# A change to a kernel

A Trainium2 kernel in raw Bass. Each change is traced through the code before it is run; then its result is given, and at the end why.

## The inputs

The reference program's inputs, by name, type and shape:

~~~text
L0_attn_x: float32 [4, 1024, 128]
L0_attn_Wq: float32 [128, 128]
L0_attn_bq: float32 [128]
L0_attn_Wk: float32 [128, 128]
L0_attn_bk: float32 [128]
L0_attn_Wv: float32 [128, 128]
L0_attn_bv: float32 [128]
L0_attn_Wo: float32 [128, 128]
L0_attn_bo: float32 [128]
L0_ffn_ew: float32 [6, 3]
L0_ffn_act_w: float32 [6]
L0_ffn_We: float32 [20, 128, 128]
L0_ffn_be: float32 [20, 128]
L0_ffn_Wq: float32 [6, 128, 128]
L0_ffn_Wk: float32 [6, 128, 128]
L0_ffn_Wv: float32 [6, 128, 128]
L0_ffn_Wo: float32 [6, 128, 128]
L0_ffn_ln_g: float32 [128]
L0_ffn_ln_b: float32 [128]
~~~

## The kernel

This version passes the check below. Parts that the changes do not touch are left out, as marked.

~~~python
from contextlib import ExitStack
import concourse.bass as bass
from concourse import mybir
F32 = mybir.dt.float32
BF16 = mybir.dt.bfloat16
ALU = mybir.AluOpType
ACT = mybir.ActivationFunctionType
AX = mybir.AxisListType
D = 128
B = 4
S = 1024
NODES = 6
MAX_PREV = 5
HEADS = 8
DH = 16
TERMS = 6
KR = TERMS * DH
KM = KR + 3
GROUP = 4
NB = S // 128
ATTN_STEPS = 2 * B
STEPS = ATTN_STEPS + NODES * B
SLOTS = 32
# ... lines 24 to 30 left out
def has_proj(g):
    return 0 <= g + 2 < STEPS
# ... lines 33 to 92 left out
G0 = -2
# ... lines 94 to 104 left out
def wait(eng, sem, v):
    if not isinstance(v, int) or v > 0:
        eng.wait_ge(sem, v)
LOOPS = [(1, 4), (9, 10)]
def iterations(eng, body, first=G0, last=STEPS):
    g = first
    while g <= last:
        loop = next((l for l in LOOPS if l[0] == g), None)
        if loop:
            with eng.Fori(0, loop[1]) as pair:
                body(g, pair)
                body(g + 1, pair)
            g += 2 * loop[1]
        else:
            body(g, None)
            g += 1
def edges():
    first = 0
# ... lines 123 to 128 left out
def preln_attention_cell(nc, x, Wq, bq, Wk, bk, Wv, bv, Wo, bo, ew, act_w, We, be, fWq, fWk, fWv, fWo, ln_g, ln_b, out):
    EDGES = edges()
    A_COLS = 3 * D + 3
    O_COLS = 2 * D + 1
    SETS = 2 + NODES
    def dram(name, shape, dt=F32):
        return nc.dram_tensor(name, shape, dt).ap()
    set_a = dram("set_a", [SETS, D, A_COLS])
    set_v = dram("set_v", [SETS, D, D])
    set_o = dram("set_o", [SETS, D, O_COLS])
    xt = dram("xt", [4 + 4 * NODES, D, S])
    resid = dram("resid", [2 * STEPS, D, S])
# ... lines 141 to 146 left out
    with ExitStack() as ctx:
# ... lines 148 to 153 left out
        k_aug = sb("k_aug", [128, 2, HEADS, S], BF16)
        q_aug = sb("q_aug", [128, 2, HEADS, S], BF16)
        probs = sb("probs", [128, PRING, GROUP, 512])
        v_sb = sb("v_sb", [128, 2, NB, HEADS, 32])
# ... lines 158 to 163 left out
        q1 = sb("q1", [128, S])
        k32 = sb("k32", [128, S])
        q32 = sb("q32", [128, S])
# ... lines 167 to 173 left out
        ctx_t = sb("ctx_t", [128, 2, 2, S])
        den = sb("den", [128, 2 * GROUP * S // 128])
        rden = sb("rden", [128, 2 * GROUP * S // 128])
        rden_b = sb("rden_b", [128, 2, S])
        res_sb = sb("res_sb", [128, S])
        node_t = sb("node_t", [128, S])
        xtok = sb("xtok", [128, NB, D])
        xhat = sb("xhat", [128, NB, D])
        stats = sb("stats", [128, NB, 6])
        mv = sb("mv", [128, NB, 2])
        var = sb("var", [128, NB])
        rest_t = sb("rest_t", [128, S])
        sd = sb("sd", [128, NB])
        rstd = sb("rstd", [128, NB])
        ident = sb("ident", [128, 128])
        identb = sb("identb", [128, 128], BF16)
        gain = sb("gain", [128, D])
        shift = sb("shift", [128, D])
        sc = psum("sc", [128, 3, 512])
        ring = psum("ring", [128, 2, 2, 512])
        acc = psum("acc", [128, 512])
# ... lines 195 to 207 stand in the diff
        ew_b = prep[:, 896:896 + 3 * NODES]
        aw_b = prep[:, 920:920 + NODES]
        be_c = prep[:, 928:928 + 20]
        be_rows = prep[0:20, 2688:2688 + D]
        bes = prep[:, 950:950 + 2 * NODES]
        vb = prep[:, 964:964 + NODES]
        bvo = prep[:, 972:974]
        bo_col = prep[:, 974:975]
# ... lines 216 to 222 stand in the diff
            mrow_dram mrow_loaded0 mrow_loaded1 parts_stored aug_loaded0 aug_loaded1
            den_stored den_loaded rden_done rden_stored rden_loaded ctx_done ctx_step q1_stored node_stored loaded x1_loaded
            tok_stored tok_step var_ready sd_done rstd_done xhat_done xt_stored final_step final_stored""".split()
        s = {n: sem(n) for n in names}
        ring_free = [s["ring_free0"], s["ring_free1"]]
# ... lines 228 to 230 left out
        def ring_use(g, use):
            at = ring_uses(g).index(use)
            return at, (TOTAL[g]["ring"] + at) % 2
        def claim(pe, g, pair, use):
            at, r = ring_use(g, use)
# ... lines 236 to 239 left out
            wait(pe, ring_free[r], v)
            return ring[:, r]
        def filled(eng, g, pair, use):
            at, r = ring_use(g, use)
            eng.wait_ge(s["ring_full"], value("ring", g, pair, at + 1))
            return ring[:, r], ring_free[r]
        def evacuated(eng, g, pair, use):
            at, r = ring_use(g, use)
            v = (TOTAL[g]["ring"] + at) // 2 + 1
            if pair is not None:
                v = v + (TOTAL[g + 2]["ring"] - TOTAL[g]["ring"]) // 2 * pair
            eng.wait_ge(ring_free[r], v)
            if eng.engine == mybir.EngineType.SP and pair is not None:
                eng.sem_inc(s["sp_tick"], 1)
        def evacuated_before(eng, g, pair):
            n = TOTAL[g]["ring"] - 1
            v = n // 2 + 1
            if pair is not None:
                v = v + (TOTAL[g + 2]["ring"] - TOTAL[g]["ring"]) // 2 * pair
# ... lines 259 to 317 stand in the diff
                    eng.sem_inc(s["sp_tick"], 1)
            def weight_set(step):
                if isinstance(step, int):
                    return step % 2 if step < ATTN_STEPS else 2 + (step - ATTN_STEPS) // B
                return (step - ATTN_STEPS) // B + 2
# ... lines 323 to 332 left out
            def loads_for(g, pair):
                if has_proj(g):
                    st = g + 2 if pair is None else pair * 2 + (g + 2)
                    sp.dma_start(xk[:, :], xt[source(st, "k")]).then_inc(s["loaded"], 16)
                    sp.dma_start(xq[:, :], xt[source(st, "q")]).then_inc(s["loaded"], 16)
                    sp.dma_start(w_a[:, :], set_a[weight_set(st)]).then_inc(s["loaded"], 16)
                if has_max(g):
                    st = g + 1 if pair is None else pair * 2 + (g + 1)
                    sp.dma_start(xv[:, :], xt[source(st, "v")]).then_inc(s["loaded"], 16)
                    sp.dma_start(w_v[:, :], set_v[weight_set(st)]).then_inc(s["loaded"], 16)
                if has_out(g):
                    st = g - 1 if pair is None else pair * 2 + (g - 1)
                    sp.dma_start(w_o[:, :], set_o[weight_set(st)]).then_inc(s["loaded"], 16)
                    at = st if g - 1 < ATTN_STEPS else st + STEPS
                    sp.dma_start(res_sb[:, :], resid[at]).then_inc(s["loaded"], 16)
            def aug_loads(g, hg):
                par = g % 2
                heads = slice(GROUP * hg, GROUP * hg + GROUP)
                src_k = parts_k[par][:, heads].rearrange("a h d t -> a d h t")
                src_q = parts_q[par][:, heads].rearrange("a h d t -> a d h t")
                for t, (pk, pq) in enumerate([(0, 0), (0, 1), (0, 2), (1, 0), (1, 1), (2, 0)]):
                    sp.dma_start(k_aug[DH * t:DH * t + DH, par, heads, :], src_k[pk]).then_inc(aug_loaded[hg], 16)
                    sp.dma_start(q_aug[DH * t:DH * t + DH, par, heads, :], src_q[pq]).then_inc(aug_loaded[hg], 16)
# ... lines 356 to 364 left out
            def body(g, pair):
                par = g % 2
# ... lines 367 to 379 left out
                if has_out(g):
# ... lines 381 to 383 left out
                    for j in range(GROUP):
                        src = rdens.rearrange("(g h) t -> h g t", g=2)[j:j + 1]
                        sp.dma_start(rden_b[32 * j:32 * j + 32, :, :], src.broadcast_to([32, 2, S])).then_inc(s["rden_loaded"], 16)
                if has_proj(g):
                    st = g + 2 if pair is None else pair * 2 + (g + 2)
                    evacuated(sp, g, pair, ("q1", 0))
                    sp.dma_start(resid[st + STEPS], q1[:, :]).then_inc(s["q1_stored"], 16)
                    hold(sp, s["k_split"], value("proj", g, pair, 1))
                    sp.dma_start(parts_k[par].rearrange("a h d t -> (h d) a t"), ksp[:, :, :]).then_inc(s["parts_stored"], 16)
                    hold(sp, s["q_split"], value("proj", g, pair, 1))
                    sp.dma_start(parts_q[par].rearrange("a h d t -> (h d) a t"), qsp[:, :, :]).then_inc(s["parts_stored"], 16)
                if has_out(g):
                    evacuated(sp, g, pair, ("out", 0))
                    st = g - 1 if pair is None else pair * 2 + (g - 1)
                    if tail(g) == "":
                        if g - 1 < ATTN_STEPS:
                            sp.dma_start(resid[st + 1], node_t[:, :]).then_inc(s["node_stored"], 16)
                        else:
                            sp.dma_start(xt[st], node_t[:, :]).then_inc(s["node_stored"], 16)
# ... lines 403 to 409 left out
                if tail(g):
                    b = (g - 1) // 2 if pair is None else pair + (g - 1) // 2
                    if tail(g) == "mid":
                        evacuated(sp, g, pair, ("t1", 0))
                        sp.dma_start(x1_tok[b], xtok[:, :, :]).then_inc(s["tok_stored"], 16)
                        evacuated(sp, g, pair, ("t2", 0))
                        sp.dma_start(xt[b + 4], rest2).then_inc(s["xt_stored"], 16)
# ... lines 417 to 422 stand in the diff
                        evacuated(sp, g, pair, ("q", 0))
                        hold(sp, s["q1_stored"], value("proj", g, pair, 16, 16))
                    if has_max(g):
                        evacuated(sp, g, pair, ("v", 0))
                    if has_out(g):
                        evacuated(sp, g, pair, ("out", 0))
                    if has_out(g) and tail(g) == "":
                        hold(sp, s["node_stored"], node_value(g, pair))
                    if tail(g) == "mid":
# ... lines 432 to 438 stand in the diff
            def node_value(g, pair):
                n = sum(1 for i in range(G0, g + 1) if has_out(i) and tail(i) == "")
                if pair is None:
                    return 16 * n
                per = sum(1 for i in (g + 1, g + 2) if has_out(i) and tail(i) == "")
                return 16 * n + 16 * per * pair
            rest2 = rest_t[:, :]
            res_tok = rest_t[:, :].rearrange("p (k d) -> p k d", k=NB)
            loads_for(G0, None)
            for g in range(G0, LOOPS[1][0]):
                body(g, None)
            iterations(sp, body, LOOPS[1][0])
            hold(sp, s["final_stored"], 16 * B)
            hold(sp, s["node_stored"], node_value(STEPS, None))
# ... lines 453 to 514 stand in the diff
                    last = pe.matmul(region[:, half, :], w, src[:, 512 * half:512 * half + 512], start=True, stop=True)
                last.then_inc(s["ring_full"], 1)
            def chore(g, pair, use):
                kind, hg = use
                if kind == "k":
# ... lines 520 to 550 left out
                else:
# ... lines 552 to 556 left out
                    for k in range(NB):
                        src = node_t[:, 128 * k:128 * k + 128] if kind == "t1" else xhat[:, k, :]
                        last = pe.transpose(region[:, k // 4, 128 * (k % 4):128 * (k % 4) + 128], src, ident[:, :])
                    last.then_inc(s["ring_full"], 1)
            def score(g, pair, n, j):
                i = 4 * n + j
                before = i - 2 if i >= 3 else (-1, 0, -2)[i]
                wait(pe, s["exp_done"], value("scores", g, pair, before))
                hg, qh, kc = n // 16, n // 8 % 2, n % 8
                h = GROUP * hg + j
                pe.matmul(sc[:, i % 3, :], k_aug[0:KM, g % 2, h, 128 * kc:128 * kc + 128],
                          q_aug[0:KM, g % 2, h, 512 * qh:512 * qh + 512], start=True, stop=True).then_inc(s["scores_ready"], 1)
            def max_scores(g, pair, u):
                hg, qb, h = u // 32, u % 32 // 4, u // 32 * GROUP + u % 4
                region = claim(pe, g, pair, ("max", u))
                par = (g + 1) % 2
# ... lines 573 to 576 left out
            def pv(g, pair, t):
                par, t_in = (g % 2, t) if t >= 0 else ((g - 1) % 2, t + SLOTS)
                hg, kc = t_in // 16, t_in % 8
                pe.wait_ge(s["exp_done"], value("scores", g, pair, 4 * (t + 1)))
                if kc == 0:
                    wait(pe, s["acc_free"], value("acc", g, pair, t_in // 8 + has_out(g)))
# ... lines 583 to 586 left out
            def body(g, pair):
                for n in range(SLOTS):
                    for use in chores(g, n):
                        chore(g, pair, use)
                    if has_max(g) and n % 16 == 0:
                        pe.wait_ge(aug_loaded[n // 16], aug_value(g, pair))
                    if has_b(g) and n % 16 == 0:
                        pe.wait_ge(mrow_loaded[n // 16], mrow_value(g, pair))
                    for half in range(2):
                        if has_b(g):
                            score(g, pair, n, 2 * half)
                            score(g, pair, n, 2 * half + 1)
                        if has_max(g):
                            max_scores(g, pair, 2 * n + half)
                    for t in pv_slots(g, n):
                        pv(g, pair, t)
            def aug_value(g, pair):
                v = 16 * 2 * TERMS * (g + 2)
# ... lines 605 to 618 stand in the diff
                    region, free = filled(act, g, pair, use)
                    wait(act, s["k_split"], value("proj", g, pair))
                    act.activation(k32[:, :], flat(region), ACT.Identity, bias=w_a[:, 3 * D + 2:3 * D + 3]).then_inc(free, 1)
                elif kind == "q1":
                    region, free = filled(act, g, pair, use)
                    if g > G0:
                        act.wait_ge(s["q1_stored"], value("proj", g, pair, 0, 16))
                    act.activation(q1[:, :], flat(region), ACT.Identity, bias=w_a[:, 3 * D:3 * D + 1]).then_inc(free, 1)
                elif kind == "q":
                    region, free = filled(act, g, pair, use)
                    wait(act, s["q_split"], value("proj", g, pair))
                    act.activation(q32[:, :], flat(region), ACT.Identity, bias=w_a[:, 3 * D + 1:3 * D + 2]).then_inc(free, 1)
                elif kind == "v":
# ... lines 632 to 634 left out
                    act.activation(v_sb[:, (g + 1) % 2].rearrange("p k h e -> p (k h) e")[:, :, 0:DH],
                                   flat(region).rearrange("p (a e) -> p a e", e=DH), ACT.Copy).then_inc(free, 1)
                elif kind == "mrow":
                    region, free = filled(act, g, pair, use)
                    wait(act, s["mrow_dram"], value("mrow", g, pair, (0 if hg else int(has_b(g))) * 16 - 16, 16))
                    act.activation(mrow_sb[:, hg, :], flat(region)[0:3 * GROUP, :], ACT.Copy).then_inc(free, 1)
                elif kind == "t2":
                    region, free = filled(act, g, pair, use)
                    act.activation(rest_t[:, :], flat(region), ACT.Copy).then_inc(free, 1)
            def body(g, pair):
                for n in range(SLOTS):
                    for use in chores(g, n):
                        chore(g, pair, use)
                    if n == AT_DEN and has_out(g):
                        context(g, pair, (g - 1) % 2, 3, 2, 0)
                    if n in (10, 18, 26) and has_b(g):
                        q = n // 8 - 1
                        context(g, pair, g % 2, q, 8 * (q + 1) + 2 * has_out(g), q + has_out(g))
                    if has_b(g):
                        if n >= PRING or has_out(g):
                            act.wait_ge(s["pv_done"], value("pv", g, pair, n - PRING + 1 + 2 * has_out(g)))
                        for j in range(GROUP):
                            i = 4 * n + j
                            act.wait_ge(s["scores_ready"], value("scores", g, pair, i + 1))
                            act.activation(probs[:, n % PRING, j, :], sc[:, i % 3, :], ACT.Exp).then_inc(s["exp_done"], 1)
                    if tail(g) and n == AT_T1 + 6:
                        act.wait_ge(s["var_ready"], value("tail", g, pair, B + 1))
                        act.activation(sd[:, :], var[:, :], ACT.Sqrt).then_inc(s["sd_done"], 1)
            def context(g, pair, par, q, pvs, nth):
# ... lines 664 to 670 stand in the diff
            pool.wait_ge(s["prep_id"], 1)
            pool.affine_select(out=ident[:, :], in_=ident[:, :], compare_op=ALU.not_equal, fill=1.0, base=0,
                               pattern=[[-1, 128]], channel_multiplier=1).then_inc(s["prep_id"], 1)
# ... lines 674 to 685 stand in the diff
                pool.wait_ge(step, first + 1)
                pool.tensor_tensor(tmp, src, parts[0], ALU.subtract).then_inc(step, 1)
                pool.wait_ge(step, first + 2)
                pool.sem_inc(s["pool_tick"], 1)
                pool.tensor_copy(parts[1], tmp).then_inc(step, 1)
                pool.wait_ge(step, first + 3)
                pool.tensor_tensor(parts[2], tmp, parts[1], ALU.subtract).then_inc(done, 1)
            def m_split(g, pair, hg, nth):
                if hg:
                    evacuated_before(pool, g, pair)
                else:
# ... lines 697 to 703 stand in the diff
                part = ctx_t[:, (g - 1) % 2, :, :]
                pool.tensor_tensor(part, part, rden_b[:, :, :], ALU.mult).then_inc(s["ctx_done"], 1)
            def body(g, pair):
                if has_b(g):
                    m_split(g, pair, 1, 0)
                if has_proj(g):
                    for use, src, parts, step, done in (("k", k32, ksp, "k_step", "k_split"), ("q", q32, qsp, "q_step", "q_split")):
                        evacuated(pool, g, pair, (use, 0))
                        if g > G0:
                            pool.wait_ge(s["parts_stored"], value("proj", g, pair, 0, 32))
                        if use == "q":
                            pool.wait_ge(s["k_split"], value("proj", g, pair, 1))
                            if has_out(g):
                                pool.wait_ge(s["ctx_done"], value("out", g, pair, 1))
                        split(src[:, :], [parts[:, a, :] for a in range(3)], rest[:, :], s[step],
                              value("proj", g, pair, 0, 3), s[done])
                        if use == "k" and has_out(g):
                            context(g, pair)
                elif has_out(g):
# ... lines 723 to 770 stand in the diff
                    for c, edge in enumerate(EDGES):
                        for w, dst in ((1, bes[:, 2 * c:2 * c + 1]), (2, bes[:, 2 * c + 1:2 * c + 2]),
                                       (0, st_a[:, 2 + c, 3 * D:3 * D + 1])):
                            e = edge[w]
                            last = dve.tensor_scalar(dst, out1[:, e:e + 1], ew_b[:, 3 * c + w:3 * c + w + 1], None, ALU.mult)
                elif kind == "wt":
                    for h in range(2):
                        src = out1[:, 64 * h:64 * h + 64].rearrange("p (a e) -> p a e", e=8)
                        if i == 2:
                            dst = st_v[:, h, :]
                        else:
                            dst = st_a[:, h, D * (1 + i):D * (2 + i)]
# ... lines 783 to 791 left out
                elif kind == "bo":
                    dve.wait_ge(s["prep_step"], 2)
# ... lines 794 to 800 left out
                elif kind == "wkk":
                    last = dve.tensor_copy(st_a[:, 2 + i, 2 * D:3 * D], out1)
                elif kind == "wvv":
                    last = dve.tensor_copy(st_v[:, 2 + i, :], out1)
                elif kind == "cols":
                    dve.tensor_copy(st_a[:, 2 + i, 3 * D + 2:3 * D + 3], out1[:, 0:1])
                    last = dve.tensor_copy(vb[:, i:i + 1], out1[:, 1:2])
# ... lines 808 to 819 stand in the diff
                    region, free = filled(dve, g, pair, ("t1", 0))
                    dve.tensor_copy(xtok[:, :, :].rearrange("p k d -> p (k d)"), flat(region)).then_inc(free, 1)
                elif 1 <= k0 <= 4:
                    if k0 == 1:
                        evacuated(dve, g, pair, ("t1", 0))
# ... lines 825 to 828 left out
                elif k0 == 5:
                    dve.wait_ge(s["tok_step"], value("tail", g, pair, 1, 2))
                    dve.sem_inc(s["dve_tick"], 1)
# ... lines 832 to 837 left out
                elif k0 == 8:
                    dve.wait_ge(s["sd_done"], value("tail", g, pair, B + 1))
                    dve.reciprocal(rstd[:, :], sd[:, :]).then_inc(s["rstd_done"], 1)
                    dve.wait_ge(s["rstd_done"], value("tail", g, pair, 1))
                    if tail(g) == "last":
                        wait(dve, s["final_stored"], value("last", g, pair, 0, 16))
# ... lines 844 to 846 left out
                elif k0 == 10 and tail(g) == "last":
                    dve.wait_ge(s["xhat_done"], value("tail", g, pair, 1))
                    dve.tensor_tensor(xhat[:, :, :], xhat[:, :, :], gain[:, :].rearrange("p (o d) -> p o d", o=1).broadcast_to([128, NB, D]),
                                      ALU.mult).then_inc(s["final_step"], 1)
# ... lines 851 to 857 left out
            def body(g, pair):
                for n in range(SLOTS):
                    if n == AT_OUT and has_out(g):
                        region, free = filled(dve, g, pair, ("out", 0))
                        dve.scalar_tensor_tensor(node_t[:, :], flat(region), w_o[:, 2 * D:2 * D + 1], res_sb[:, :],
                                                 ALU.mult, ALU.add).then_inc(free, 1)
                    if n == AT_RDEN and has_out(g):
                        dve.wait_ge(s["den_loaded"], value("out", g, pair, 16, 16))
                        dve.reciprocal(rden[:, :], den[:, :]).then_inc(s["rden_done"], 1)
                    if tail(g):
                        tail_part(g, pair, n)
                    if has_max(g):
                        for u in (2 * n, 2 * n + 1):
                            region, free = filled(dve, g, pair, ("max", u))
                            dve.tensor_reduce(mx[:, u // 32, u % 32 // 4, u % 4:u % 4 + 1], region, AX.XY, ALU.max).then_inc(free, 1)
# ... lines 873 to 890 left out
~~~

## The check

Each version is built for the chip and then run in the instruction-level simulator with its race detector on. The run must end, and the outputs must be finite and agree with the reference within bounds. A version can fail by a data race, a semaphore race, a deadlock, NaN or inf, wrong values, a read of memory that it has not written, or a refusal by the build. The simulator fills memory that was never written with NaN and refuses most reads of bytes that still belong to an earlier tile.

## Change 1, to the kernel above

~~~diff
--- before.py
+++ after.py
@@ -195,13 +195,14 @@
         raw = probs[:, :, :, :].rearrange("p a b c -> p (a b c)")[:, 0:(4 + 7 * NODES) * D].rearrange(
             "p (m d) -> p m d", d=D)
         prep = v_sb[:, :, :, :, :].rearrange("p a b c d -> p (a b c d)")
-        st_a = q_aug[:, 0, :, :].rearrange("p a b -> p (a b)").bitcast(F32)[:, 0:SETS * A_COLS].rearrange(
-            "p (s c) -> p s c", s=SETS)
-        st_v = q_aug[:, 1, 0:2, :].rearrange("p a b -> p (a b)").bitcast(F32).rearrange("p (s c) -> p s c", s=SETS)
-        st_o = q_aug[:, 1, 2:4, :].rearrange("p a b -> p (a b)").bitcast(F32)[:, 0:2 * O_COLS].rearrange(
-            "p (s c) -> p s c", s=2)
-        st_z = q_aug[:, 1, 4:8, :].rearrange("p a b -> p (a b)").bitcast(F32)[:, 0:NODES * O_COLS].rearrange(
-            "p (s c) -> p s c", s=NODES)
+        half_q = q_aug[:, 1, :, :].rearrange("p a b -> p (a b)").bitcast(F32)
+        half_k = k_aug[:, 1, :, :].rearrange("p a b -> p (a b)").bitcast(F32)
+        st_a = half_q[:, 0:SETS * A_COLS].rearrange("p (s c) -> p s c", s=SETS)
+        st_o = half_q[:, SETS * A_COLS:SETS * A_COLS + 2 * O_COLS].rearrange("p (s c) -> p s c", s=2)
+        st_v = half_k[:, 0:SETS * D].rearrange("p (s c) -> p s c", s=SETS)
+        st_z = half_k[:, SETS * D:SETS * D + NODES * O_COLS].rearrange("p (s c) -> p s c", s=NODES)
+        x_in = [ctx_t[:, b // 2, b % 2, :].rearrange("p (k d) -> p k d", k=NB) for b in range(B)]
+        x_out = [rden_b[:, 0, :], rden_b[:, 1, :], node_t[:, :], rest_t[:, :]]
         ones_col = prep[:, 2561:2562]
         wek_t, wev_t, wo_t = prep[:, 0:D], prep[:, D:2 * D], prep[:, 2 * D:3 * D]
         wo_c = prep[:, 3 * D:7 * D].rearrange("p (t j e) -> p t j e", t=4, j=4)
@@ -216,7 +217,7 @@
         rows = prep[0:1, 1024:1024 + NODES * D]
         brow = prep[0:1, 2048:2048 + 4 * D].rearrange("p (w h c) -> p w h c", w=2, h=2)
         one = prep[0:1, 2560:2561]
-        names = """prep_in prep_jobs prep_evac prep_made prep_stored prep_zero prep_ones prep_zeroed prep_cleared
+        names = """prep_in1 prep_in2 prep_x_stored prep_ln prep_jobs prep_evac prep_made prep_stored prep_zero prep_ones prep_zeroed prep_cleared
             prep_id prep_x prep_norm prep_step ones_set consts
             scores_ready exp_done pv_done acc_ready acc_free ring_full ring_free0 ring_free1
             k_split q_split m_split k_step q_step m_step pool_tick dve_tick sp_tick
@@ -259,59 +260,72 @@
             eng.wait_ge(ring_free[n % 2], v)
         def flat(region):
             return region.rearrange("p a b -> p (a b)")
-        JOBS = [("be", 0)] + [("wt", w) for w in range(3)] + [("bcol", 0), ("wo_t", 0), ("bo", 0)] + [("wo_c", t) for t in range(4)]
+        JOBS = [("wt", w) for w in range(3)] + [("bcol", 0), ("x_t", 0), ("xhat_t", 0)]
+        FIRST_JOBS = len(JOBS)
+        JOBS += [("x_t", 1), ("xhat_t", 1), ("wo_t", 0), ("bo", 0)] + [("wo_c", t) for t in range(4)] + [("be", 0)]
         JOBS += [(kind, c) for c in range(NODES) for kind in ("wek_t", "wev_t", "wkk", "wvv", "cols", "row")]
-        JOBS += [(kind, b) for b in range(B) for kind in ("x_t", "xhat_t")]
+        JOBS += [(kind, b) for b in (2, 3) for kind in ("x_t", "xhat_t")]
         job_at = {j: n for n, j in enumerate(JOBS)}
-        N_PREP_IN = 4 + 7 * NODES + 7 + 4
-        N_STORED = 2 * B + 3 + 3 * NODES
+        N_IN1 = 3 + 4
+        N_IN2 = 7 + 7 * NODES + 1
+        N_STORED1 = 4
+        N_STORED = 2 * B + 2 + 3 + 3 * NODES
         @block.sync
         def _(sp):
-            n_in = 0
-            def load(dst, src):
-                nonlocal n_in
-                sp.dma_start(dst, src).then_inc(s["prep_in"], 16)
-                n_in += 1
-            for n, w in enumerate((Wq, Wk, Wv, Wo)):
-                load(raw[:, n, :], w)
+            def load(dst, src, part):
+                sp.dma_start(dst, src).then_inc(s[f"prep_in{part}"], 16)
+            def x_store(b, what):
+                sp.wait_ge(s["prep_evac"], job_at[what, b] + 1)
+                dst, m = (resid[2 * b], 2 * b) if what == "x_t" else (xt[b], 2 * b + 1)
+                sp.dma_start(dst, x_out[m % 4]).then_inc(s["prep_x_stored"], 16)
+            for b in range(B):
+                sp.dma_start(x_in[b], x[b].rearrange("(k p) d -> p k d", p=128)).then_inc(s["prep_x"], 16)
+                if b == 0:
+                    for n, w in enumerate((Wq, Wk, Wv)):
+                        load(raw[:, n, :], w, 1)
+                    sp.wait_ge(s["prep_zero"], 1)
+                    for w, bias in enumerate((bq, bk)):
+                        for h in range(2):
+                            load(brow[:, w, h, :].rearrange("p (a e) -> p a e", e=DH)[:, :, 0:8],
+                                 bias[64 * h:64 * h + 64].rearrange("(o a e) -> o a e", o=1, e=8), 1)
+            load(raw[:, 3, :], Wo, 2)
+            load(be_rows, be, 2)
+            load(bvo[:, 0:1], bv.rearrange("(d o) -> d o", o=1), 2)
+            load(bvo[:, 1:2], bo.rearrange("(d o) -> d o", o=1), 2)
+            load(ew_b, ew.rearrange("(o c) w -> o (c w)", o=1).partition_broadcast(128), 2)
+            load(aw_b, act_w.rearrange("(o c) -> o c", o=1).partition_broadcast(128), 2)
+            load(gain[:, :], ln_g.rearrange("(o c) -> o c", o=1).partition_broadcast(128), 2)
+            load(shift[:, :], ln_b.rearrange("(o c) -> o c", o=1).partition_broadcast(128), 2)
             for c, (eq, ek, ev) in enumerate(EDGES):
                 for n, w in enumerate((We[eq], We[ek], We[ev], fWq[c], fWk[c], fWv[c], fWo[c])):
-                    load(raw[:, 4 + 7 * c + n, :], w)
-            sp.wait_ge(s["prep_zero"], 1)
-            load(be_rows, be)
-            load(bvo[:, 0:1], bv.rearrange("(d o) -> d o", o=1))
-            load(bvo[:, 1:2], bo.rearrange("(d o) -> d o", o=1))
-            load(ew_b, ew.rearrange("(o c) w -> o (c w)", o=1).partition_broadcast(128))
-            load(aw_b, act_w.rearrange("(o c) -> o c", o=1).partition_broadcast(128))
-            load(gain[:, :], ln_g.rearrange("(o c) -> o c", o=1).partition_broadcast(128))
-            load(shift[:, :], ln_b.rearrange("(o c) -> o c", o=1).partition_broadcast(128))
-            for w, bias in enumerate((bq, bk)):
-                for h in range(2):
-                    load(brow[:, w, h, :].rearrange("p (a e) -> p a e", e=DH)[:, :, 0:8],
-                         bias[64 * h:64 * h + 64].rearrange("(o a e) -> o a e", o=1, e=8))
-            assert n_in == N_PREP_IN
-            for b in range(B):
-                if b:
-                    sp.wait_ge(s["prep_evac"], job_at["x_t", b - 1] + 1)
-                    sp.wait_ge(s["prep_norm"], b)
-                sp.dma_start(xtok[:, :, :], x[b].rearrange("(k p) d -> p k d", p=128)).then_inc(s["prep_x"], 16)
-                sp.wait_ge(s["prep_evac"], job_at["x_t", b] + 1)
-                sp.dma_start(resid[2 * b], k32[:, :]).then_inc(s["prep_stored"], 16)
-                sp.wait_ge(s["prep_evac"], job_at["xhat_t", b] + 1)
-                sp.dma_start(xt[b], q32[:, :]).then_inc(s["prep_stored"], 16)
-            sp.wait_ge(s["prep_made"], 1)
-            sp.dma_start(set_a.rearrange("s p c -> p s c"), st_a).then_inc(s["prep_stored"], 16)
-            sp.dma_start(set_v.rearrange("s p c -> p s c"), st_v).then_inc(s["prep_stored"], 16)
-            sp.dma_start(set_o[0:2].rearrange("s p c -> p s c"), st_o).then_inc(s["prep_stored"], 16)
-            for c in range(NODES):
-                sp.dma_start(set_o[2 + c], st_z[:, c, :]).then_inc(s["prep_zeroed"], 16)
-            sp.wait_ge(s["prep_zeroed"], 16 * NODES)
-            for c in range(NODES):
-                for hg in range(2):
-                    sp.dma_start(set_o[2 + c, :, hg * D:hg * D + D].rearrange("(j e) o -> j e o", e=32)[:, 0:DH, :],
-                                 fWo[c][64 * hg:64 * hg + 64, :].rearrange("(j d) o -> j d o", j=4)).then_inc(s["prep_stored"], 16)
-                sp.dma_start(set_o[2 + c, DH:DH + 1, 0:D], rows[:, c * D:(c + 1) * D]).then_inc(s["prep_stored"], 16)
-            sp.wait_ge(s["prep_stored"], 16 * N_STORED)
+                    load(raw[:, 4 + 7 * c + n, :], w, 2)
+            x_store(0, "x_t")
+            x_store(0, "xhat_t")
+            for h in range(2):
+                sp.dma_start(set_a[h], st_a[:, h, :]).then_inc(s["prep_x_stored"], 16)
+            sp.wait_ge(s["prep_x_stored"], 16 * N_STORED1)
+            def second_part():
+                x_store(1, "x_t")
+                x_store(1, "xhat_t")
+                sp.wait_ge(s["prep_cleared"], 2)
+                for c in range(NODES):
+                    sp.wait_ge(s["prep_step"], 3)
+                    sp.dma_start(set_o[2 + c], st_z[:, c, :]).then_inc(s["prep_zeroed"], 16)
+                sp.wait_ge(s["prep_evac"], job_at["row", NODES - 1] + 1)
+                sp.dma_start(set_a[2:].rearrange("s p c -> p s c"), st_a[:, 2:, :]).then_inc(s["prep_stored"], 16)
+                sp.dma_start(set_v.rearrange("s p c -> p s c"), st_v).then_inc(s["prep_stored"], 16)
+                sp.dma_start(set_o[0:2].rearrange("s p c -> p s c"), st_o).then_inc(s["prep_stored"], 16)
+                sp.wait_ge(s["prep_zeroed"], 16 * NODES)
+                for c in range(NODES):
+                    for hg in range(2):
+                        sp.dma_start(set_o[2 + c, :, hg * D:hg * D + D].rearrange("(j e) o -> j e o", e=32)[:, 0:DH, :],
+                                     fWo[c][64 * hg:64 * hg + 64, :].rearrange("(j d) o -> j d o", j=4)).then_inc(s["prep_stored"], 16)
+                    sp.dma_start(set_o[2 + c, DH:DH + 1, 0:D], rows[:, c * D:(c + 1) * D]).then_inc(s["prep_stored"], 16)
+                for b in (2, 3):
+                    x_store(b, "x_t")
+                    x_store(b, "xhat_t")
+                sp.wait_ge(s["prep_stored"], 16 * (3 + 3 * NODES))
+                sp.wait_ge(s["prep_x_stored"], 16 * (N_STORED1 + 6))
             def hold(eng, sem_, v):
                 wait(eng, sem_, v)
                 if not isinstance(v, int):
@@ -417,6 +431,9 @@
                     else:
                         hold(sp, s["final_step"], value("last", g, pair, 3, 3))
                         sp.dma_start(out[(g - 1) % B].rearrange("(k p) d -> p k d", p=128), xhat[:, :, :]).then_inc(s["final_stored"], 16)
+                if g == G0:
+                    aug_loads(g, 1)
+                    second_part()
                 if g < STEPS:
                     n = g + 1
                     if has_proj(g):
@@ -432,7 +449,7 @@
                         hold(sp, s["xt_stored"], value("mid", g, pair, 16, 16))
                         hold(sp, s["tok_stored"], value("mid", g, pair, 16, 16))
                     loads_for(n, pair)
-                if has_proj(g):
+                if has_proj(g) and g > G0:
                     if has_b(g):
                         hold(sp, s["scores_ready"], value("scores", g, pair, 128))
                     aug_loads(g, 1)
@@ -453,62 +470,60 @@
             hold(sp, s["mrow_dram"], value("mrow", STEPS, None, 0, 16))
         @block.tensor
         def _(pe):
-            pe.wait_ge(s["prep_id"], 3)
-            pe.wait_ge(s["prep_in"], 16 * N_PREP_IN)
-            for n, (kind, i) in enumerate(JOBS):
-                region = ring[:, n % 2]
-                out1 = region[:, 0, 0:D]
-                after = n - 1
-                base = 4 + 7 * i
-                if kind == "be":
-                    last = pe.transpose(out1[:, 0:20], be_rows, ident[0:20, 0:20])
-                elif kind == "wt":
-                    wait(pe, s["prep_evac"], after)
-                    last = pe.transpose(out1, raw[:, i, :], ident[:, :])
-                elif kind == "bcol":
-                    wait(pe, s["prep_evac"], after)
-                    for w in range(2):
-                        for h in range(2):
-                            last = pe.matmul(region[:, 0, 2 * w + h:2 * w + h + 1], brow[:, w, h, :], one, start=True, stop=True)
-                elif kind == "wo_t":
-                    pe.wait_ge(s["prep_evac"], after)
-                    last = pe.transpose(out1, raw[:, 3, :], ident[:, :])
-                elif kind == "bo":
-                    pe.wait_ge(s["prep_evac"], n)
-                    last = pe.matmul(out1[:, 0:1], wo_t, bvo[:, 0:1], start=True, stop=True)
-                elif kind == "wo_c":
-                    pe.wait_ge(s["prep_evac"], after)
-                    pe.wait_ge(s["prep_step"], 2)
-                    last = pe.transpose(out1, wo_c[:, i].rearrange("p j e -> p (j e)"), ident[:, :])
-                elif kind in ("wek_t", "wev_t"):
-                    pe.wait_ge(s["prep_evac"], after)
-                    last = pe.transpose(out1, raw[:, base + (1 if kind == "wek_t" else 2), :], ident[:, :])
-                elif kind in ("wkk", "wvv"):
-                    pe.wait_ge(s["prep_evac"], n)
-                    w, at = (wek_t, 4) if kind == "wkk" else (wev_t, 5)
-                    last = pe.matmul(out1, w, raw[:, base + at, :], start=True, stop=True)
-                elif kind == "cols":
-                    pe.wait_ge(s["prep_evac"], after)
-                    pe.matmul(out1[:, 0:1], raw[:, base + 4, :], bes[:, 2 * i:2 * i + 1], start=True, stop=True)
-                    last = pe.matmul(out1[:, 1:2], raw[:, base + 5, :], bes[:, 2 * i + 1:2 * i + 2], start=True, stop=True)
-                elif kind == "row":
-                    pe.wait_ge(s["prep_evac"], n)
-                    last = pe.matmul(out1[0:1, :], vb[:, i:i + 1], raw[:, base + 6, :], start=True, stop=True)
-                else:
-                    if kind == "x_t":
+            def jobs(first, last_job):
+                for n in range(first, last_job):
+                    kind, i = JOBS[n]
+                    region = ring[:, n % 2]
+                    out1 = region[:, 0, 0:D]
+                    after = n - 1
+                    base = 4 + 7 * i
+                    if kind == "be":
                         pe.wait_ge(s["prep_evac"], after)
-                        pe.wait_ge(s["prep_x"], 16 * (i + 1))
-                        src = xtok
+                        last = pe.transpose(out1[:, 0:20], be_rows, ident[0:20, 0:20])
+                    elif kind == "wt":
+                        wait(pe, s["prep_evac"], after)
+                        last = pe.transpose(out1, raw[:, i, :], ident[:, :])
+                    elif kind == "bcol":
+                        wait(pe, s["prep_evac"], after)
+                        for w in range(2):
+                            for h in range(2):
+                                last = pe.matmul(region[:, 0, 2 * w + h:2 * w + h + 1], brow[:, w, h, :], one, start=True, stop=True)
+                    elif kind == "wo_t":
+                        wait(pe, s["prep_evac"], after)
+                        last = pe.transpose(out1, raw[:, 3, :], ident[:, :])
+                    elif kind == "bo":
+                        pe.wait_ge(s["prep_evac"], n)
+                        last = pe.matmul(out1[:, 0:1], wo_t, bvo[:, 0:1], start=True, stop=True)
+                    elif kind == "wo_c":
+                        wait(pe, s["prep_evac"], after)
+                        pe.wait_ge(s["prep_step"], 2)
+                        last = pe.transpose(out1, wo_c[:, i].rearrange("p j e -> p (j e)"), ident[:, :])
+                    elif kind in ("wek_t", "wev_t"):
+                        wait(pe, s["prep_evac"], after)
+                        last = pe.transpose(out1, raw[:, base + (1 if kind == "wek_t" else 2), :], ident[:, :])
+                    elif kind in ("wkk", "wvv"):
+                        pe.wait_ge(s["prep_evac"], n)
+                        w, at = (wek_t, 4) if kind == "wkk" else (wev_t, 5)
+                        last = pe.matmul(out1, w, raw[:, base + at, :], start=True, stop=True)
+                    elif kind == "cols":
+                        wait(pe, s["prep_evac"], after)
+                        pe.matmul(out1[:, 0:1], raw[:, base + 4, :], bes[:, 2 * i:2 * i + 1], start=True, stop=True)
+                        last = pe.matmul(out1[:, 1:2], raw[:, base + 5, :], bes[:, 2 * i + 1:2 * i + 2], start=True, stop=True)
+                    elif kind == "row":
+                        pe.wait_ge(s["prep_evac"], n)
+                        last = pe.matmul(out1[0:1, :], vb[:, i:i + 1], raw[:, base + 6, :], start=True, stop=True)
                     else:
-                        pe.wait_ge(s["prep_evac"], after)
-                        pe.wait_ge(s["prep_norm"], i + 1)
-                        src = xhat
-                    for k in range(NB):
-                        last = pe.transpose(region[:, k // 4, 128 * (k % 4):128 * (k % 4) + 128], src[:, k, :], ident[:, :])
-                last.then_inc(s["prep_jobs"], 1)
-            pe.wait_ge(s["prep_evac"], len(JOBS))
-            pe.wait_ge(s["consts"], 1)
-            pe.wait_ge(s["ones_set"], 2)
+                        if kind == "x_t":
+                            wait(pe, s["prep_evac"], after)
+                            pe.wait_ge(s["prep_x"], 16 * (i + 1))
+                            src = x_in[i]
+                        else:
+                            wait(pe, s["prep_evac"], after)
+                            pe.wait_ge(s["prep_norm"], i + 1)
+                            src = xhat
+                        for k in range(NB):
+                            last = pe.transpose(region[:, k // 4, 128 * (k % 4):128 * (k % 4) + 128], src[:, k, :], ident[:, :])
+                    last.then_inc(s["prep_jobs"], 1)
             def project(g, pair, use, w, src, ready=None):
                 region = claim(pe, g, pair, use)
                 for half in range(2):
@@ -605,14 +620,25 @@
                 return v if pair is None else v + 16 * 2 * TERMS * 2 * pair
             def mrow_value(g, pair):
                 return 16 * (g + 1) if pair is None else pair * 32 + 16 * (g + 1)
-            iterations(pe, body)
+            pe.wait_ge(s["prep_id"], 3)
+            pe.wait_ge(s["prep_in1"], 16 * N_IN1)
+            pe.wait_ge(s["prep_step"], 1)
+            jobs(0, FIRST_JOBS)
+            pe.wait_ge(s["prep_evac"], FIRST_JOBS)
+            body(G0, None)
+            pe.wait_ge(s["prep_in2"], 16 * N_IN2)
+            evacuated(pe, G0, None, ("q1", 0))
+            evacuated(pe, G0, None, ("q", 0))
+            jobs(FIRST_JOBS, len(JOBS))
+            pe.wait_ge(s["prep_evac"], len(JOBS))
+            pe.wait_ge(s["consts"], 2)
+            pe.wait_ge(s["ones_set"], 2)
+            iterations(pe, body, G0 + 1)
         @block.scalar
         def _(act):
-            for b in range(B):
+            def deviation(b):
                 act.wait_ge(s["var_ready"], b + 1)
                 act.activation(sd[:, :], var[:, :], ACT.Sqrt).then_inc(s["sd_done"], 1)
-            act.wait_ge(s["prep_evac"], len(JOBS))
-            act.wait_ge(s["prep_stored"], 16 * N_STORED)
             def chore(g, pair, use):
                 kind, hg = use
                 if kind == "k":
@@ -664,7 +690,14 @@
                 act.wait_ge(s["pv_done"], value("pv", g, pair, pvs))
                 act.activation(ctx_t[:, par, q // 2, 512 * (q % 2):512 * (q % 2) + 512], acc[:, :],
                                ACT.Copy).then_inc(s["acc_free"], 1)
-            iterations(act, body)
+            deviation(0)
+            body(G0, None)
+            for b in range(1, B):
+                deviation(b)
+            act.wait_ge(s["prep_evac"], len(JOBS))
+            act.wait_ge(s["prep_stored"], 16 * (3 + 3 * NODES))
+            act.wait_ge(s["prep_x_stored"], 16 * (N_STORED1 + 6))
+            iterations(act, body, G0 + 1)
         @block.gpsimd
         def _(pool):
             pool.memset(ident[:, :], 0.0).then_inc(s["prep_id"], 1)
@@ -674,12 +707,8 @@
             pool.wait_ge(s["prep_id"], 2)
             pool.tensor_copy(identb[:, :], ident[:, :]).then_inc(s["prep_id"], 1)
             pool.wait_ge(s["prep_id"], 3)
-            pool.memset(k_aug[KR:KM, :, :, :], -1.0).then_inc(s["consts"], 1)
-            pool.wait_ge(s["prep_evac"], len(JOBS))
-            pool.wait_ge(s["prep_stored"], 16 * N_STORED)
-            for par in range(2):
-                pool.wait_ge(s["consts"], 1) if par == 0 else pool.wait_ge(s["ones_set"], 1)
-                pool.memset(v_sb[:, par].rearrange("p k h e -> p (k h) e")[:, :, DH:32], 1.0).then_inc(s["ones_set"], 1)
+            pool.memset(k_aug[KR:KM, 0, :, :], -1.0).then_inc(s["consts"], 1)
+            pool.wait_ge(s["consts"], 1)
             def split(src, parts, tmp, step, first, done):
                 pool.sem_inc(s["pool_tick"], 1)
                 pool.tensor_copy(parts[0], src).then_inc(step, 1)
@@ -697,7 +726,6 @@
                     evacuated(pool, g, pair, ("max", 31))
                 split(mx[:, hg], [msp[:, hg, :, a, :] for a in range(3)], mrest[:, hg], s["m_step"],
                       value("mrow", g, pair, 3 * nth, 3), s["m_split"])
-            pool.wait_ge(s["ones_set"], 2)
             def context(g, pair):
                 wait(pool, s["k_split"], value("proj", g, pair, int(has_proj(g))))
                 pool.wait_ge(s["rden_loaded"], value("out", g, pair, 16 * GROUP, 16 * GROUP))
@@ -723,48 +751,65 @@
                     context(g, pair)
                 if has_max(g):
                     m_split(g, pair, 0, int(has_b(g)))
-            iterations(pool, body)
+            body(G0, None)
+            pool.wait_ge(s["q_split"], 1)
+            pool.wait_ge(s["prep_evac"], len(JOBS))
+            pool.wait_ge(s["prep_stored"], 16 * (3 + 3 * NODES))
+            for par in range(2):
+                if par:
+                    pool.wait_ge(s["ones_set"], 1)
+                pool.memset(v_sb[:, par].rearrange("p k h e -> p (k h) e")[:, :, DH:32], 1.0).then_inc(s["ones_set"], 1)
+            pool.wait_ge(s["ones_set"], 2)
+            pool.memset(k_aug[KR:KM, 1, :, :], -1.0).then_inc(s["consts"], 1)
+            pool.wait_ge(s["consts"], 2)
+            iterations(pool, body, G0 + 1)
         @block.vector
         def _(dve):
             dve.memset(prep[:, :], 0.0).then_inc(s["prep_zero"], 1)
-            dve.memset(q_aug[:, :, :, :].rearrange("p a b c -> p (a b c)").bitcast(F32), 0.0).then_inc(s["prep_cleared"], 1)
+            dve.memset(st_a[:, :, :], 0.0).then_inc(s["prep_cleared"], 1)
+            dve.memset(half_k[:, 0:SETS * D + NODES * O_COLS], 0.0).then_inc(s["prep_cleared"], 1)
             dve.wait_ge(s["prep_zero"], 1)
-            dve.wait_ge(s["prep_cleared"], 1)
+            dve.wait_ge(s["prep_cleared"], 2)
             dve.memset(prep[:, 2560:2562], 1.0).then_inc(s["prep_step"], 1)
             dve.wait_ge(s["prep_id"], 2)
-            dve.wait_ge(s["prep_in"], 16 * N_PREP_IN)
-            dve.wait_ge(s["prep_step"], 1)
             for h in range(2):
                 dve.tensor_copy(st_a[:, h, 0:D], ident[:, :])
-                dve.tensor_copy(st_o[:, h, 2 * D:], ones_col)
-            for c, (eq, ek, ev) in enumerate(EDGES):
-                base = 4 + 7 * c
-                dve.tensor_scalar(st_a[:, 2 + c, 0:D], raw[:, base, :], ew_b[:, 3 * c:3 * c + 1], None, ALU.mult)
-                dve.tensor_copy(st_z[:, c, 2 * D:], aw_b[:, c:c + 1])
-                dve.tensor_scalar(st_a[:, 2 + c, D:2 * D], raw[:, base + 3, :], DH ** -0.5, None, ALU.mult)
-            for t in range(4):
-                last = dve.tensor_copy(wo_c[:, t, :, 0:8], raw[:, 3, 32 * t:32 * t + 32].rearrange("p (j e) -> p j e", e=8))
-            last.then_inc(s["prep_step"], 1)
+            def second_operands():
+                dve.wait_ge(s["prep_in2"], 16 * N_IN2)
+                dve.wait_ge(s["prep_step"], 1)
+                for h in range(2):
+                    dve.tensor_copy(st_o[:, h, 2 * D:], ones_col)
+                for t in range(4):
+                    last = dve.tensor_copy(wo_c[:, t, :, 0:8], raw[:, 3, 32 * t:32 * t + 32].rearrange("p (j e) -> p j e", e=8))
+                last.then_inc(s["prep_step"], 1)
+                for c in range(NODES):
+                    base = 4 + 7 * c
+                    dve.tensor_scalar(st_a[:, 2 + c, 0:D], raw[:, base, :], ew_b[:, 3 * c:3 * c + 1], None, ALU.mult)
+                    dve.tensor_scalar(st_a[:, 2 + c, D:2 * D], raw[:, base + 3, :], DH ** -0.5, None, ALU.mult)
+                    last = dve.tensor_copy(st_z[:, c, 2 * D:], aw_b[:, c:c + 1])
+                last.then_inc(s["prep_step"], 1)
             factor = 8 ** -0.5
             for n, (kind, i) in enumerate(JOBS):
                 region = ring[:, n % 2]
                 out1 = region[:, 0, 0:D]
+                if n == FIRST_JOBS:
+                    second_operands()
                 if kind == "x_t":
                     dve.wait_ge(s["prep_x"], 16 * (i + 1))
                     for k in range(NB):
-                        last = dve.bn_stats(stats[:, k, :], xtok[:, k, :])
-                    last.then_inc(s["prep_step"], 1)
-                    dve.wait_ge(s["prep_step"], 3 + 3 * i)
+                        last = dve.bn_stats(stats[:, k, :], x_in[i][:, k, :])
+                    last.then_inc(s["prep_ln"], 1)
+                    dve.wait_ge(s["prep_ln"], 1 + 3 * i)
                     for k in range(NB):
                         last = dve.bn_aggr(mv[:, k, :], stats[:, k, :])
-                    last.then_inc(s["prep_step"], 1)
-                    dve.wait_ge(s["prep_step"], 4 + 3 * i)
+                    last.then_inc(s["prep_ln"], 1)
+                    dve.wait_ge(s["prep_ln"], 2 + 3 * i)
                     dve.tensor_scalar(var[:, :], mv[:, :, 1], 1e-5, None, ALU.add).then_inc(s["var_ready"], 1)
                     dve.wait_ge(s["sd_done"], i + 1)
-                    dve.reciprocal(rstd[:, :], sd[:, :]).then_inc(s["prep_step"], 1)
-                    dve.wait_ge(s["prep_step"], 5 + 3 * i)
+                    dve.reciprocal(rstd[:, :], sd[:, :]).then_inc(s["prep_ln"], 1)
+                    dve.wait_ge(s["prep_ln"], 3 + 3 * i)
                     for k in range(NB):
-                        last = dve.tensor_scalar(xhat[:, k, :], xtok[:, k, :], mv[:, k, 0:1], rstd[:, k:k + 1], ALU.subtract, ALU.mult)
+                        last = dve.tensor_scalar(xhat[:, k, :], x_in[i][:, k, :], mv[:, k, 0:1], rstd[:, k:k + 1], ALU.subtract, ALU.mult)
                     last.then_inc(s["prep_norm"], 1)
                 dve.wait_ge(s["prep_jobs"], n + 1)
                 if kind == "be":
@@ -808,12 +853,12 @@
                 elif kind == "row":
                     last = dve.tensor_copy(rows[:, i * D:(i + 1) * D], out1[0:1, :])
                 elif kind == "x_t":
-                    wait(dve, s["prep_stored"], 32 * i)
-                    last = dve.tensor_copy(k32[:, :], flat(region))
+                    if i >= 2:
+                        dve.wait_ge(s["prep_x_stored"], 16 * (N_STORED1 + 2 * (i - 2)))
+                    last = dve.tensor_copy(x_out[2 * i % 4], flat(region))
                 else:
-                    last = dve.tensor_copy(q32[:, :], flat(region))
+                    last = dve.tensor_copy(x_out[(2 * i + 1) % 4], flat(region))
                 last.then_inc(s["prep_evac"], 1)
-            dve.sem_inc(s["prep_made"], 1)
             def tail_part(g, pair, n):
                 k0 = n - AT_T1
                 if k0 == 0:
~~~

### Trace

**Step 1. Hunks in order.**
- Hunk 1 moves st_a and st_o into q_aug half 1 and st_v and st_z into k_aug half 1. It adds x_in over ctx_t and x_out over rden_b, node_t and rest_t.
- Hunk 2 changes the semaphore names: prep_in is split, and prep_x_stored and prep_ln are new.
- Hunk 3 reorders JOBS and the SP preparation, and defines second_part.
- Hunks 4 and 5 call second_part after aug_loads(g, 1) at G0.
- Hunk 6 turns the PE preparation into jobs(first, last_job). Hunk 7 runs 6 jobs, then body(G0), then the rest.
- Hunks 8 and 9 do the same on ACT with deviation(b).
- Hunks 10 to 12 split pool's constants and move ones_set after body(G0).
- Hunks 13 and 14 alter DVE: narrower memsets, second_operands, prep_ln, x_in and x_out.

**Step 2. Do the new views fit?** One half is 8·1024 bf16, or 4096 fp32. st_a takes 8·387 = 3096 and st_o 514 more, 3610 in all. st_v takes 1024 and st_z 1542, 2566 in all. Both fit. x_in[b] is a 1024-float row of ctx_t, and each x_out is [128, 1024]. No overlap among them.

**Step 3. Does body(G0) touch staging?** G0 = -2 gives par 0. Its aug_loads write k_aug[:, 0] and q_aug[:, 0], while staging sits in half 1. Half 1 is first loaded at g = -1, which SP reaches after second_part has waited for `prep_stored`. Pool's -1 rows of half 1 come after `prep_stored` too. The overlap closes there.

**Step 4. Are unzeroed staging bytes stored?** st_a is cleared, and half_k is cleared over exactly 2566 floats, so st_v and st_z are covered. st_o is no longer cleared. Its column 2·D gets ones_col; columns 0 to 2·D come from the wo_c jobs, whose evacuation is left out. Four full [128, 128] transposes would cover 2 sets by 2 halves, and nothing printed contradicts that.

**Step 5. First jobs.** JOBS starts wt 0, 1, 2, bcol, x_t 0, xhat_t 0, so FIRST_JOBS = 6. `prep_in1` receives 3 + 4 = 7 loads, and N_IN1 = 7. The brow loads follow `sp.wait_ge(s["prep_zero"], 1)`. `one` is covered by PE's `prep_step` 1. `prep_in2` receives Wo, be, bv, bo, ew, act_w, gain and shift, 8 loads, plus 42; N_IN2 = 7 + 42 + 1 = 50. Both counts agree.

**Step 6. PSUM ring between parts.** G0 uses k, q1 and q on ring 0, 1, 0. PE waits `evacuated` for q1 and q, then job 6 writes ring 0. ACT has finished reading both regions, so no PE and ACT bank overlap arises. Job 6 waits for prep_evac 5, already at 6. At the end PE waits for all evacuations before g = -1.

**Step 7. Deadlock?** DVE at x_t 1 needs sd_done 2. ACT gives that after body(G0), which needs PE's G0 body, which needs 6 evacuations and SP's loads. SP's loads need prep_x_stored 64, from two x stores and two set_a stores, all ready after evacuation 6. DVE can reach evacuation 6 without the second part. SP at G0 needs q1, k_split and q_split from ACT and pool, both free to run. No cycle.

**Step 8. Do the four x loads have distinct waits?** SP runs, for b = 0 to 3:
`sp.dma_start(x_in[b], ...).then_inc(s["prep_x"], 16)`.
Between b = 0 and b = 1 SP issues weight and bias loads and waits only for prep_zero. Between 1, 2 and 3 nothing stands. No wait on prep_x exists on SP. DVE at x_t 0 does `dve.wait_ge(s["prep_x"], 16 * (i + 1))`, value 16, then bn_stats over x_in[0]. PE waits for the same value before transposing.

The old loop issued x[b] only after x_t b-1 was evacuated, and that needed the earlier count. At most one load was outstanding, so each value had one source. Those waits were removed with the single xtok buffer.

Are the loads ordered by their queue? The Trainium skill's page "DMA: Bandwidth & Descriptors" states that completion is not FIFO per issuing engine, and that two DMAs in flight sharing a semaphore can satisfy an intermediate count before the first has landed. prep_zero depends only on DVE's memset, so it does not prove x[0] landed. Taken alone, the count 16 can therefore be made of increments from x[1], or a mixture, while x_in[0] is partly unwritten. The same holds, taken alone, for 32 at i = 1 and 48 at i = 2. Taken alone, only 64 at i = 3 is unambiguous. This one stays open as a fault.

**Step 9. prep_x_stored.** The first 64 is safe: SP holds `16 * N_STORED1` before issuing more, and i = 2 waits for 64. At i = 3 DVE waits for 16·(4 + 2) = 96 before writing x_out[2], read by `x_store(1, "x_t")`. Later, x_store(2, "x_t") is issued once x_t 2 is evacuated, before DVE reaches i = 3, and no SP wait on prep_x_stored intervenes. Thus, with that count taken alone, b = 1's two increments and b = 2's can all contribute to 96. In practice the b = 1 stores are older by the waits on prep_evac and prep_zeroed. A second instance of the same question.

**Step 10. Remaining DVE counts.** prep_ln goes 1, 2, 3 for i = 0 and 4, 5, 6 for i = 1; waits 1 + 3i, 2 + 3i and 3 + 3i match. prep_step is 1, 2, 3, raised by DVE alone; SP waits for 3 before storing st_z. xhat for i = 1 is rewritten after DVE waited on job 5's prep_jobs, so the transposes have ended.

**Step 11. Late aliases.** v_sb gets its ones after prep_evac of all jobs and prep_stored of 3 + 18 stores, which covers rows. ACT waits for both stored counts before g = -1. ctx_t, rden_b, node_t and rest_t are reused by consumers after those points.

**Step 12. Weighing.** Capacities, counts, clears and aliases close. The shared prep_x, with four loads in flight and waits at 16, 32 and 48, was left open in step 8; it is met first, at DVE's or PE's x_t 0. prep_x_stored at 96 repeats it later. If it is a fault, the early wait could also appear as an access race on x_in[0], but its root would be that different increments can meet it. The forecast is a semaphore race; the remaining doubt is whether the detector treats DMAs of one queue as completing in order.

Verdict before the run: it fails with a semaphore race (chance of passing: 24 in 100).

### Result

The version passed the check.

## Why change 1 passed

A near version failed with a data race:

~~~text
PsumBankConflict: PSUM bank conflict (core 0): PE WRITE(ring) and the earlier DVE READ(ring) both use PSUM bank 3, partitions 0-31, and nothing orders them: the earlier instruction is DVE instruction #101 and engine PE is only synchronized with DVE instructions through #100.
Prior Instruction I-13144 : DVE TensorCopy wait:S[prep_jobs]>=13 out=[dt.float32@q_aug_set+7449:[[8192, 128], [1, 128]]] in=[dt.float32@ring_set:[[2048, 128], [1, 128]]]  update:S[prep_evac]++1
[cut]
~~~

From that version to this one:

~~~diff
--- before.py
+++ after.py
@@ -479,4 +479,5 @@
                     base = 4 + 7 * i
                     if kind == "be":
+                        pe.wait_ge(s["prep_evac"], after)
                         last = pe.transpose(out1[:, 0:20], be_rows, ident[0:20, 0:20])
                     elif kind == "wt":
~~~

The easiest place to break was the moved `("be", 0)` job. The old list put it first, at n = 0, where no earlier preparation job had used its ring half, so it needed no `prep_evac` wait. The new list puts it after the three `wt` jobs, `bcol`, four x jobs, `wo_t`, `bo` and four `wo_c` jobs, so n = 14. `region = ring[:, n % 2]` then gives it half 0, last used by job 12, `("wo_c", 2)`.

Its line `pe.wait_ge(s["prep_evac"], after)` has `after` = 13, so jobs 0 to 12 are evacuated before the transpose writes. The near version lacks only this line. PE's last such wait there is job 13's, with value 12, which covers jobs 0 to 11. The message agrees: the unordered DVE TensorCopy carries `wait:S[prep_jobs]>=13`, which is job 12. It writes `q_aug_set`, where `st_o` lies, and reads bank 3, which PE then writes.

The deciding rule is the message's: accesses by two engines to one PSUM bank and the same partitions must be ordered. The PSUM skill page says the same for bank × quadrant on the chip.

The trace in hindsight. Step 8 made the shared `prep_x` count the verdict: "This one stays open as a fault". The DMA skill page does say that increments of several DMAs in flight can fill 16, 32 or 48. The run passed, so the checker did not report it; why is not shown, likely because PE's full wait on `prep_in1` before x_t 0, and PE's and DVE's on `prep_in2` before x_t 1, cover the x loads issued before them on SP's queue. The passing version keeps this shared count, and the one at `prep_x_stored` 96 in step 9. The simulator run does not show what a chip would do with either. What went wrong was taking each count alone, without the full waits on `prep_in1`, `prep_in2` and `prep_zeroed`, whose DMAs follow on SP's queue.

Step 6 checked the ring only between the parts. No step followed it inside `jobs`, where `be` had moved from n = 0 to n = 14. The printed list and `after = n - 1` show both the danger and its guard. Step 6 also gave G0's ring order as k, q1, q, which no printed line sets. Step 1 misnumbers the diff, which has 12 hunks and not 14: ACT's part is in hunks 7 and 8, pool's in 9 to 11, and DVE's in 11 and 12.

To carry over. When a job list that alternates between two PSUM halves is reordered, recompute each moved job's index and check that it waits for the evacuation of the job two places before it, above all a job that used to be first and needed no wait.
